# A change to a kernel

A Trainium2 kernel in raw Bass. Each change is traced through the code before it is run; then its result is given, and at the end why.

## The inputs

The reference program's inputs, by name, type and shape:

~~~text
L0_attn_x: float32 [4, 1024, 128]
L0_attn_Wq: float32 [128, 128]
L0_attn_bq: float32 [128]
L0_attn_Wk: float32 [128, 128]
L0_attn_bk: float32 [128]
L0_attn_Wv: float32 [128, 128]
L0_attn_bv: float32 [128]
L0_ffn_Wqkv: float32 [6, 128, 3072]
L0_ffn_q_scale: float32 [6, 64]
L0_ffn_k_scale: float32 [6, 64]
L0_ffn_Wo: float32 [6, 1024, 128]
L0_ffn_ln_g: float32 [6, 128]
L0_ffn_ln_b: float32 [6, 128]
L0_ffn_W1: float32 [6, 128, 682]
L0_ffn_b1: float32 [6, 682]
L0_ffn_W2: float32 [6, 341, 128]
L0_ffn_b2: float32 [6, 128]
L0_c: float32 [4, 128]
L0_wmod: float32 [128, 768]
~~~

## The kernel

This version passes the check below. Parts that the changes do not touch are left out, as marked.

~~~python
from contextlib import ExitStack
import concourse.bass as bass
from concourse import mybir
F32 = mybir.dt.float32
BF16 = mybir.dt.bfloat16
F32R = mybir.dt.float32r
ALU = mybir.AluOpType
ACT = mybir.ActivationFunctionType
AX = mybir.AxisListType
P = 128
B, S, D = 4, 1024, 128
DEPTH, HEADS, DH, WIN = 6, 16, 64, 32
INNER = HEADS * DH
DFF = int(D * 4 * 2 / 3)
QK_SCALE = 8.0
TOK = B * S
TILES = TOK // P
TPB = S // P
OCT = 8
PAIRS = OCT // 2
UPT = HEADS // OCT
UNITS = TILES * UPT
UNROLL = 4 * UPT
TPI = UNROLL // UPT
STEPS = DEPTH * UNITS
KEYS = 2 * WIN
PITCH = S + 1
HIST = 1
CH = 3
CW = [P, P, DFF - 2 * P]
BLK = 512
BLOCKS = TOK // BLK
NEG = -1.0e30
LNEPS = 1e-5
PARTS = ((0, 0), (0, 1), (1, 0))
RN_SCALE = 256.0
FFN_BANKS = (4, 6, 7)
SECTIONS = ((0, 0), (1, 0), (0, 1), (1, 1), (2, 0), (2, 1))
HALF = 2 * P
NORMS = ((0, 0), (1, 0), (0, 1), (2, 0), (1, 1), (3, 0), (2, 1), (3, 1))
NORM_AT = {bw: n for n, bw in enumerate(NORMS)}
def block_at(step, place):
    b = step // UNROLL - 2
    return b if step % UNROLL == place and 0 <= b < DEPTH * BLOCKS else None
def renewed_at(step, place):
    layer = (step - place) // UNITS
    return layer if (step - place) % UNITS == 0 and 0 < layer < DEPTH else None
def is_unit(n):
    return 0 <= n < STEPS
def build(nc, x, w_attn, b_qk, b_v, Wqkv, Wo, W1, W2, cols, b1_cols, gains, c_t, wmod, rot_tab, out):
    ctx = ExitStack()
    with ctx:
        def sb(name, shape, dt=F32):
            return ctx.enter_context(nc.sbuf_tensor(name, shape, dt))
        def sem(name):
            return ctx.enter_context(nc.semaphore(name))
        psum = ctx.enter_context(nc.psum_tensor("psum", [P, 8, 512], F32))
        bank = [psum[:, i, :] for i in range(8)]
# ... lines 59 to 77 left out
        sq = sb("sq", [P, 2 * OCT, DH])
        yT = sq[:, :, :].rearrange("p h d -> p (h d)").rearrange("p (h n) -> p h n", n=BLK)
        clamp_c = sb("clamp_c", [P, 2, B])
        rot_raw = sb("rot_raw", [P, TPB, 2, 2, DH])
        rot = sb("rot", [P, TPI, 2, 2, DH])
        qk_gain = sb("qk_gain", [P, DEPTH, 2, 2, DH])
        wqkv = sb("wqkv", [P, 3, INNER])
        whi = sb("whi", [P, 3, INNER], F32R)
        wlo = sb("wlo", [P, 3, INNER], F32R)
        wparts = (whi, wlo)
        wo = sb("wo", [P, INNER // P, D])
        wo_next = sb("wo_next", [P, INNER // P, D])
        w1 = sb("w1", [P, 2 * DFF])
        w2 = sb("w2", [P, CH, D])
        b1_col = sb("b1_col", [P, DEPTH, 2, CH])
        vec_cols = sb("vec_cols", [P, 3, DEPTH])
        lng_col, lnb_col, b2_col = (vec_cols[:, i, :] for i in range(3))
        xtok = sb("xtok", [P, TILES, D])
        xs_in = sb("xs_in", [P, B * PITCH])
        x_mid = sb("x_mid", [P, B * PITCH])
        xsh = sb("xsh", [P, 2, HALF])
        xhi = sb("xhi", [P, TPI, P], F32R)
        xlo = sb("xlo", [P, TPI, P], F32R)
        xparts = (xhi, xlo)
# ... lines 102 to 120 left out
        aoT = sb("aoT", [P, 2, HEADS // 2, P])
# ... lines 122 to 135 left out
        names = """xhi_ready projq_ready projk_ready x_first x_in small_in const_in gain_in ones_ready id_zero id_ready mask_ready pad_ready
            silu_step silu_ready wide_ready modp_ready mod_ready gap_ready clamp_step
            gst_step gmv_ready gve_step grstd_ready gxn_ready gtr_ready gh_ready gq_ready gqk_ready gv_ready gvt_step gvs_ready
            gs_ready gm_step gm_ready ge_ready gt_ready gte_a gte_d go_ready gri_step gx_ready gout_ready
            wqkv_in wo_in w1_in w2_in
            sqq_ready sqk_ready ssq_ready ssk_ready sg_ready ln_ready rn_ready rotq_ready rotk_ready add_ready qkr_ready trq_ready trk_ready seed_ready bits_set
            q_ready qk_ready sim_ready max_ready sub_ready p_ready pt_ready pts_ready vp_ready vs_ready pv_ready
            ri_ready aot_ready wo_ready x_mid_ready rot_made wo_moved pn_ready xs_ready w_hi w_lo sum_ready
            f_x f_m f_xc f_sq f_v f_ln f_rs f_xn f_xnT f_gate f_a f_gel f_u f_y f_out
            y_ready y_tr yo_ready y_sent""".split()
        s = {n: sem(n) for n in names}
        xsh_in = [sem(f"xsh_in{h}") for h in range(2)]
        vsh_in = [sem(f"vsh_in{k}") for k in range(2 * UPT)]
        block = ctx.enter_context(nc.Block())
        def need(eng, what, value):
            if value > 0:
                eng.wait_ge(s[what], value)
        @block.sync
        def _(sp):
            for b in range(B):
                sp.dma_start(xtok[:, b * TPB:(b + 1) * TPB, :],
                             x[b].rearrange("(t p) d -> p t d", p=P)).then_inc(s["x_in" if b else "x_first"], 16)
            sp.dma_start(wqkv[:, :, :].rearrange("p k n -> p (k n)"), Wqkv[0]).then_inc(s["wqkv_in"], 16)
            sp.dma_start(wo[:, :, :].rearrange("p k n -> p (k n)"), Wo[0]).then_inc(s["wo_in"], 16)
            sp.dma_start(w1[:, :], W1[0]).then_inc(s["w1_in"], 16)
            sp.dma_start(w2[:, :, :].rearrange("p k n -> p (k n)"), W2[0]).then_inc(s["w2_in"], 16)
            def x_half(n):
                if not is_unit(n) or n % 4:
                    return
                k = n // 4
                if n == 0:
                    sp.wait_ge(s["gout_ready"], 2)
                if n == UNROLL:
                    sp.wait_ge(s["gout_ready"], 2 * B)
                need(sp, "xs_ready", k)
                need(sp, "f_out", n // UNROLL - BLOCKS + 1)
                tile = n // UPT % TILES
                col = tile * P + tile // TPB + HIST
                sp.dma_start(xsh[0:64, k % 2, :], xs_in[0:64, col:col + HALF]).then_inc(xsh_in[k % 2], 16)
                sp.dma_start(xsh[64:P, k % 2, :], xs_in[64:P, col - 1:col - 1 + HALF]).then_inc(xsh_in[k % 2], 16)
            def values_shifted(n):
                if not is_unit(n):
                    return
                tp, oc = n // UPT % 2, n % UPT
                need(sp, "vs_ready", n + 1)
                need(sp, "pv_ready", n - 3)
                sp.dma_start(vsh[WIN:P, tp, oc, :], vtok[0:P - WIN, tp, oc, :]).then_inc(vsh_in[n % 4], 16)
                sp.dma_start(vsh[0:WIN, tp, oc, :], vtok[P - WIN:P, 1 - tp, oc, :]).then_inc(vsh_in[n % 4], 16)
            def ffn_fetched(b):
                if b is None:
                    return
                if b == 0:
                    sp.wait_ge(s["pad_ready"], 1)
                need(sp, "x_mid_ready", b * TPI + TPI)
                need(sp, "f_xnT", b)
                col = b % BLOCKS * BLK + b % BLOCKS // 2 + 1
                sp.dma_start(ff_x[0:64], x_mid[0:64, col:col + BLK]).then_inc(s["f_x"], 16)
                sp.dma_start(ff_x[64:P], x_mid[64:P, col - 1:col - 1 + BLK]).then_inc(s["f_x"], 16)
            for step in range(STEPS + 2 * UNROLL):
                x_half(step)
                ffn_fetched(block_at(step, 0))
                values_shifted(step - 4)
            out_v = out.rearrange("b (k t p) d -> (b k) p t d", t=4, p=P)
            for i in range(BLOCKS // 2):
                for h in range(2):
                    sp.wait_ge(s["yo_ready"], i * 2 + h + 1)
                    sp.dma_start(out_v[i * 2 + h], yout[:, h, :, :]).then_inc(s["y_sent"], 16)
            sp.wait_ge(s["y_sent"], 16 * BLOCKS)
        @block.gpsimd
        def _(pool):
# ... lines 206 to 233 left out
            def global_inverse(n):
                pool.wait_ge(s["gmv_ready"], n + 1)
                pool.tensor_tensor(vare[:, :], mv[:, :, 1], eps_row[:, :], ALU.add).then_inc(s["gve_step"], 1)
                pool.wait_ge(s["gve_step"], n + 1)
                pool.tensor_tensor(rstd[:, :], vare[:, :], minus_half[:, :], ALU.pow).then_inc(s["grstd_ready"], 1)
            def weights_low(layer, k):
                w, oc = SECTIONS[k]
                part = (slice(None), w, slice(oc * 512, oc * 512 + 512))
                pool.wait_ge(s["w_hi"], layer * len(SECTIONS) + k + 1)
                pool.tensor_tensor(wlo[part], wqkv[part], whi[part].bitcast(F32), ALU.subtract).then_inc(s["w_lo"], 1)
            global_inverse(0)
            for k in range(len(SECTIONS)):
                weights_low(0, k)
            for n in range(1, 2 * B):
                global_inverse(n)
            pool.wait_ge(s["go_ready"], B * TPB)
            pool.memset(x_mid[:, 0:B * PITCH:PITCH], 0.0).then_inc(s["pad_ready"], 1)
            def rotated(n):
                if not is_unit(n):
                    return
                need(pool, "rotq_ready", n + 1)
                need(pool, "rotk_ready", n + 1)
                need(pool, "qkr_ready", n)
                pool.tensor_tensor(qks[:, :, :], rcos, rsin, ALU.add).then_inc(s["add_ready"], 1)
            def normed(n):
                if not is_unit(n):
                    return
                need(pool, "add_ready", n + 1)
                need(pool, "rn_ready", n + 1)
                need(pool, "trk_ready", n - 1)
                pool.tensor_tensor(qkr[:, n % 2, :, :], qks[:, :, :], rnorm[:, :].unsqueeze(2).to_broadcast([P, 2 * OCT, DH]),
                                   ALU.mult).then_inc(s["qkr_ready"], 1)
            def probabilities(n):
                if not is_unit(n):
                    return
                need(pool, "ri_ready", n + 1)
                need(pool, "pt_ready", n)
                pool.tensor_tensor(probn[:, :, :], prob[:, n % 2, :, :], psumr[:, n % 2, 1, :].unsqueeze(2).to_broadcast([P, OCT, KEYS]),
                                   ALU.mult).then_inc(s["pn_ready"], 1)
            def x_low(n):
                if not is_unit(n) or n % 4:
                    return
                h = n // 4 % 2
                part = (slice(None), slice(2 * h, 2 * h + 2), slice(None))
                pool.wait_ge(s["xhi_ready"], n // 4 + 1)
                pool.tensor_tensor(xlo[part], xsh[:, h, :].rearrange("p (a n) -> p a n", n=P), xhi[part].bitcast(F32),
                                   ALU.subtract).then_inc(s["xs_ready"], 1)
            def rotary_gains(n):
                if not is_unit(n) or n % UPT:
                    return
                tile, layer = n // UPT, n // UNITS
                need(pool, "rotk_ready", n - 6)
                pool.tensor_tensor(rot[:, tile % TPI, :, :, :].rearrange("p k n d -> p (k n d)"),
                                   rot_raw[:, tile % TPB, :, :, :].rearrange("p k n d -> p (k n d)"),
                                   qk_gain[:, layer, :, :, :].rearrange("p k n d -> p (k n d)"), ALU.mult).then_inc(s["rot_made"], 1)
            def low_renewed(layer, *sections):
                if layer is None:
                    return
                for k in sections:
                    weights_low(layer, k)
            def ffn_normed(b):
                if b is None:
                    return
                pool.wait_ge(s["f_rs"], b + 1)
                pool.tensor_tensor(ff_x[:, :], ff_x[:, :], ff_n[:, :], ALU.mult).then_inc(s["f_xn"], 1)
            pool.wait_ge(s["gain_in"], 16 * 2)
            for step in range(STEPS + 2 * UNROLL):
                low_renewed(renewed_at(step, -1), 0, 1)
                low_renewed(renewed_at(step, 0), 2, 3)
                low_renewed(renewed_at(step, 2), 4)
                low_renewed(renewed_at(step, 3), 5)
                ffn_normed(block_at(step, 4))
                x_low(step)
                rotary_gains(step)
                probabilities(step - 5)
                rotated(step - 1)
                normed(step - 1)
        @block.scalar
        def _(act):
            act.preload_act_table_set("natural_log_exp_and_others")
            act.dma_start(c_col[:, :], c_t).then_inc(s["small_in"], 16)
            act.dma_start(wmod_sb[:, :], wmod).then_inc(s["small_in"], 16)
            act.dma_start(wa[:, :, :], w_attn).then_inc(s["small_in"], 16)
            act.dma_start(bqk_col[:, :], b_qk).then_inc(s["small_in"], 16)
            act.dma_start(bv_row[:, :], b_v.to_broadcast([P, D])).then_inc(s["small_in"], 16)
            act.dma_start(rot_raw[:, :, :, :, :], rot_tab).then_inc(s["gain_in"], 16)
            act.dma_start(qk_gain[:, :, :, :, :].rearrange("p l a b d -> p (l a b d)"),
                          gains.to_broadcast([P, DEPTH * 4 * DH])).then_inc(s["gain_in"], 16)
            act.dma_start(vec_cols[:, :, :], cols).then_inc(s["const_in"], 16)
            act.dma_start(b1_col[:, :, :, :], b1_cols).then_inc(s["const_in"], 16)
            act.wait_ge(s["small_in"], 16 * 5)
            act.activation(silu_t[:, 0, :], c_col[:, :], ACT.Exp, scale=-1.0).then_inc(s["silu_step"], 1)
            act.wait_ge(s["modp_ready"], 1)
            act.activation(mod_col[:, :, :], bank[0][:, 0:6 * B].rearrange("p (k b) -> p k b", b=B), ACT.Copy).then_inc(s["modp_ready"], 1)
            act.wait_ge(s["mod_ready"], 1)
            def normed_first(b):
                for half in range(2):
                    act.wait_ge(s["gtr_ready"], NORM_AT[b, 0] * 2 + half + 1)
                    act.activation(hT[:, half * 512:half * 512 + 512], bank[half], ACT.Identity, scale=mod_col[:, 1, b:b + 1],
                                   bias=mod_col[:, 0, b:b + 1]).then_inc(s["gh_ready"], 1)
            def normed_second(b, half):
                act.wait_ge(s["gtr_ready"], NORM_AT[b, 1] * 2 + half + 1)
                col = b * PITCH + HIST + half * 512
                act.activation(xs_in[:, col:col + 512], bank[5 if b == B - 1 and half else 7], ACT.Identity,
                               scale=mod_col[:, 4, b:b + 1], bias=mod_col[:, 3, b:b + 1]).then_inc(s["gout_ready"], 1)
            def projected(b, n):
                dst = (qT, kgT)[n // 2]
                act.wait_ge(s["gq_ready"], b * 4 + n + 1)
                act.activation(dst[:, n % 2 * 512:n % 2 * 512 + 512], bank[2 + n], ACT.Identity,
                               bias=bqk_col[:, n // 2:n // 2 + 1]).then_inc(s["gqk_ready"], 1)
            def exponential_global(b, i):
                n = b * TPB + i
                act.wait_ge(s["gm_ready"], n + 1)
                if n >= 2:
                    act.wait_ge(s["gt_ready"], n - 1)
                    act.wait_ge(s["gri_step"], n - 1)
                act.activation(pg[:, i % 2, :].rearrange("p (a n) -> p a n", a=2), psum[:, i % 2 * 2:i % 2 * 2 + 2, :],
                               ACT.Exp, bias=gmax[:, i % 2, 1:2], scale=float(D) ** -0.5,
                               accum_out=gsum[:, i % 2, 0:1]).then_inc(s["ge_ready"], 1)
            def turned_global(b, i):
                n = b * TPB + i
                act.wait_ge(s["gt_ready"], n + 1)
                act.wait_ge(s["go_ready"], n)
                act.activation(pgT[:, 0:4, :], bank[4].rearrange("p (a n) -> p a n", a=4), ACT.Copy).then_inc(s["gte_a"], 1)
            def weights_high(layer, k):
                w, oc = SECTIONS[k]
                part = (slice(None), w, slice(oc * 512, oc * 512 + 512))
                act.wait_ge(s["wqkv_in"], (layer + 1) * 16)
                need(act, ("projq_ready", "projk_ready", "vp_ready")[w], layer * UNITS - 1 + oc)
                act.activation(whi[part], wqkv[part], ACT.Copy).then_inc(s["w_hi"], 1)
            normed_first(0)
            for n in range(4):
                projected(0, n)
            for b in range(B):
                exponential_global(b, 0)
                exponential_global(b, 1)
# ... lines 370 to 387 left out
            def attended(n):
                if not is_unit(n):
                    return
                tp, oc = n // UPT % 2, n % UPT
                need(act, "pv_ready", n + 1)
                need(act, "wo_ready", n // UPT - 1)
                act.activation(aoT[:, tp, oc * PAIRS:(oc + 1) * PAIRS, :].rearrange("p a (h n) -> p a h n", h=2),
                               psum[:, 6:8, 0:256].rearrange("p h (a n) -> p a h n", n=64), ACT.Copy).then_inc(s["aot_ready"], 1)
            def inverse_norm(n):
                if not is_unit(n):
                    return
                need(act, "sg_ready", n + 1)
                act.activation(lnss[:, :], ssg[:, :], ACT.Ln, scale=RN_SCALE * RN_SCALE).then_inc(s["ln_ready"], 1)
                need(act, "ln_ready", n + 1)
                need(act, "qkr_ready", n)
                act.activation(rnorm[:, :], lnss[:, :], ACT.Exp, scale=-0.5).then_inc(s["rn_ready"], 1)
            def x_high(n):
                if not is_unit(n) or n % 4:
                    return
                k = n // 4
                h = k % 2
                part = (slice(None), slice(2 * h, 2 * h + 2), slice(None))
                act.wait_ge(xsh_in[h], (k // 2 + 1) * 32)
                need(act, "vp_ready", n - 4)
                act.activation(xhi[part], xsh[:, h, :].rearrange("p (a n) -> p a n", n=P), ACT.Copy).then_inc(s["xhi_ready"], 1)
            def square(n, w):
                if not is_unit(n):
                    return
                need(act, ("projq_ready", "projk_ready")[w], n + 1)
                need(act, ("ssq_ready", "ssk_ready")[w], n)
                act.activation(sq[:, w * OCT:(w + 1) * OCT, :], bank[w].rearrange("p (h n) -> p h n", n=DH),
                               ACT.Square).then_inc(s[("sqq_ready", "sqk_ready")[w]], 1)
            def q_turned(n):
                if not is_unit(n):
                    return
                need(act, "trq_ready", n + 1)
                need(act, "sim_ready", n)
                trq = bank[2].rearrange("p (a n) -> p a n", n=WIN)
                act.activation(qbd[0:64, :, :, 0, :].rearrange("p a b n -> p (a b) n"), trq[0:64], ACT.Copy)
                act.activation(qbd[64:P, :, :, 1, :].rearrange("p a b n -> p (a b) n"), trq[64:P], ACT.Copy).then_inc(s["q_ready"], 1)
            def probabilities_turned(n):
                if not is_unit(n):
                    return
                need(act, "pt_ready", n + 1)
                need(act, "pv_ready", n)
                act.activation(probT[:, :, :], bank[4].rearrange("p (a n) -> p a n", a=PAIRS), ACT.Copy).then_inc(s["pts_ready"], 1)
            def values(n):
                if not is_unit(n):
                    return
                need(act, "vp_ready", n + 1)
                if n >= 2:
                    act.wait_ge(vsh_in[(n - 2) % 4], ((n - 2) // 4 + 1) * 32)
                act.activation(vtok[:, n // UPT % 2, n % UPT, :], bank[5], ACT.Copy).then_inc(s["vs_ready"], 1)
            def k_turned(n):
                if not is_unit(n):
                    return
                tp, oc = n // UPT % 2, n % UPT
                turned = bank[2].rearrange("p (a n) -> p a n", a=PAIRS)
                need(act, "trk_ready", n + 1)
                if tp == 1:
                    kept = keep[:, 0:1] if n // UPT % TPB == TPB - 1 else 1.0
                    act.activation(kT[:, oc * PAIRS:(oc + 1) * PAIRS, 0:WIN], turned[:, :, P - WIN:P], ACT.Identity, scale=kept)
                act.activation(kT[:, oc * PAIRS:(oc + 1) * PAIRS, WIN + tp * P:WIN + tp * P + P], turned, ACT.Copy).then_inc(s["qk_ready"], 1)
            def mask_seeded(n):
                if not is_unit(n):
                    return
                if n == 0:
                    act.wait_ge(s["bits_set"], 1)
                need(act, "sub_ready", n)
                entry = 1 if n // UPT % TPB else 0
                act.activation(bank[3].rearrange("p (a k) -> p a k", a=PAIRS),
                               mask[:, entry:entry + 1, :, :].rearrange("p a b k -> p a (b k)").to_broadcast([P, PAIRS, 2 * KEYS]),
                               ACT.Copy).then_inc(s["seed_ready"], 1)
            def exponential(n):
                if not is_unit(n):
                    return
                need(act, "sub_ready", n + 1)
                need(act, "pn_ready", n - 1)
                act.activation(prob[:, n % 2, :, :], sdiff[:, :, :], ACT.Exp).then_inc(s["p_ready"], 1)
            def ffn_square(b):
                if b is None:
                    return
                act.wait_ge(s["f_xc"], b + 1)
                act.activation(ff_n[:, :], ff_x[:, :], ACT.Square).then_inc(s["f_sq"], 1)
            def ffn_inverse(b):
                if b is None:
                    return
                act.wait_ge(s["f_v"], b + 1)
                act.activation(ff_n[:, :], bank[4], ACT.Ln, bias=eps_row[:, 0:1]).then_inc(s["f_ln"], 1)
                act.wait_ge(s["f_ln"], b + 1)
                act.activation(ff_n[:, :], ff_n[:, :], ACT.Exp, scale=-0.5).then_inc(s["f_rs"], 1)
            def ffn_affine(b):
                if b is None:
                    return
                layer = b // BLOCKS
                act.wait_ge(s["f_xn"], b + 1)
                act.activation(ff_n[:, :], ff_x[:, :], ACT.Identity, scale=lng_col[:, layer:layer + 1],
                               bias=lnb_col[:, layer:layer + 1]).then_inc(s["f_xnT"], 1)
# ... lines 486 to 492 left out
                    act.activation(gel[0:w, ch, :], bank[FFN_BANKS[ch]][0:w, :], ACT.Gelu,
                                   bias=b1_col[0:w, b // BLOCKS, 1, ch:ch + 1]).then_inc(s["f_gel"], 1)
                act.preload_act_table_set("natural_log_exp_and_others")
            def weights_fetched(layer):
                if layer is None:
                    return
                act.wait_ge(s["w_lo"], layer * len(SECTIONS))
                need(act, "wo_moved", layer - 1)
                act.dma_start(wqkv[:, :, :].rearrange("p k n -> p (k n)"), Wqkv[layer]).then_inc(s["wqkv_in"], 16)
                act.dma_start(wo_next[:, :, :].rearrange("p k n -> p (k n)"), Wo[layer]).then_inc(s["wo_in"], 16)
            def high_renewed(layer, *sections):
                if layer is None:
                    return
                for k in sections:
                    weights_high(layer, k)
            def output_renewed(layer):
                if layer is None:
                    return
                act.wait_ge(s["wo_in"], layer * 16 + 16)
                act.wait_ge(s["wo_ready"], layer * TILES)
                act.activation(wo[:, :, :], wo_next[:, :, :], ACT.Copy).then_inc(s["wo_moved"], 1)
            def ffn_renewed(layer):
                if layer is None:
                    return
                act.wait_ge(s["f_y"], layer * BLOCKS)
                act.dma_start(w1[:, :], W1[layer]).then_inc(s["w1_in"], 16)
                act.dma_start(w2[:, :, :].rearrange("p k n -> p (k n)"), W2[layer]).then_inc(s["w2_in"], 16)
            act.wait_ge(s["const_in"], 16 * 2)
            act.preload_act_table_set("natural_log_exp_and_others")
            for step in range(STEPS + 2 * UNROLL):
                weights_fetched(renewed_at(step, -8))
                output_renewed(renewed_at(step, 6))
                high_renewed(renewed_at(step, -1), 0, 1)
                high_renewed(renewed_at(step, 0), 2, 3)
                high_renewed(renewed_at(step, 2), 4)
                high_renewed(renewed_at(step, 3), 5)
                ffn_renewed(renewed_at(step, 15))
                ffn_square(block_at(step, 2))
                mask_seeded(step - 3)
                x_high(step)
                k_turned(step - 3)
                exponential(step - 4)
# ... lines 535 to 545 left out
        def _(pe):
# ... lines 547 to 557 left out
            def norm_turn(b, which, half):
                n = NORM_AT[b, which]
                out = bank[half]
                if which:
                    out = bank[5 if b == B - 1 and half else 7]
                    if half == 0:
                        pe.wait_ge(s["gvt_step"], 2 * min(b + 2, B))
                        pe.wait_ge(s["gout_ready"], 2 * b)
                    elif b < B - 1:
                        pe.wait_ge(s["gout_ready"], 2 * b + 1)
                pe.wait_ge(s["gxn_ready"], n + 1)
                for i in range(4):
                    mm = pe.transpose(out[:, i * P:(i + 1) * P], xn[:, half * 4 + i, :], ident[:, :])
                mm.then_inc(s["gtr_ready"], 1)
            def project_global(b, k):
                pe.wait_ge(s["gh_ready"], b * 2 + 2)
                for n in (2 * k, 2 * k + 1):
                    pe.matmul(bank[2 + n], wa[:, k, :], hT[:, n % 2 * 512:n % 2 * 512 + 512], start=True, stop=True).then_inc(s["gq_ready"], 1)
            def project_values(b):
                pe.wait_ge(s["gx_ready"], b * TPB)
                pe.wait_ge(s["gout_ready"], max(2 * (b - 1), 0))
                for half in range(2):
                    for i in range(4):
                        t = half * 4 + i
                        mm = pe.matmul(bank[6 + half][:, i * D:(i + 1) * D], hT[:, t * P:(t + 1) * P], wa[:, 2, :], start=True, stop=True)
                    mm.then_inc(s["gv_ready"], 1)
            def scores_global(b, i):
                n = b * TPB + i
                pe.wait_ge(s["gqk_ready"], b * 4 + 4)
                if n >= 2:
                    pe.wait_ge(s["ge_ready"], n - 1)
                for half in range(2):
                    mm = pe.matmul(bank[i % 2 * 2 + half], qT[:, i * P:(i + 1) * P], kgT[:, half * 512:half * 512 + 512],
                                   start=True, stop=True)
                mm.then_inc(s["gs_ready"], 1)
            def turn_global(b, i):
                n = b * TPB + i
                pe.wait_ge(s["ge_ready"], n + 1)
                pe.wait_ge(s["gte_a"], n)
                pe.wait_ge(s["gte_d"], n)
                for k in range(TPB):
                    mm = pe.transpose(bank[4 + k // 4][:, k % 4 * P:k % 4 * P + P], pg[:, i % 2, k * P:(k + 1) * P], ident[:, :])
                mm.then_inc(s["gt_ready"], 1)
            def attend_global(b, i):
                n = b * TPB + i
                pe.wait_ge(s["gte_a"], n + 1)
                pe.wait_ge(s["gte_d"], n + 1)
                pe.wait_ge(s["gx_ready"], n)
                pe.wait_ge(s["gvs_ready"], b * 2 + 2)
                for k in range(TPB):
                    mm = pe.matmul(bank[6][:, 0:D], pgT[:, k, :], vg[:, k, :], start=(k == 0), stop=(k == TPB - 1))
                mm.then_inc(s["go_ready"], 1)
# ... lines 610 to 632 left out
                    project_global(b + 1, 1)
                    project_values(b + 1)
            for half in range(2):
                norm_turn(B - 1, 1, half)
            def project(out, n, w):
                ti, oc = n // UPT % TPI, n % UPT
                if n % UNITS < UPT:
                    pe.wait_ge(s["w_lo"], n // UNITS * len(SECTIONS) + ((0, 1), (2, 3), (4, 5))[oc if w < 2 else 2][w if w < 2 else oc] + 1)
                for k, (xp, wp_) in enumerate(PARTS):
                    mm = pe.matmul(out, xparts[xp][:, ti, :], wparts[wp_][:, w, oc * 512:(oc + 1) * 512], start=(k == 0), stop=(k == 2))
                return mm
            def projection(n, w):
                if not is_unit(n):
                    return
                if n % 4 == 0:
                    pe.wait_ge(s["xs_ready"], n // 4 + 1)
                need(pe, ("rotq_ready", "rotk_ready")[w], n)
                project(bank[w], n, w).then_inc(s[("projq_ready", "projk_ready")[w]], 1)
            def scores(n):
                if not is_unit(n):
# ... lines 653 to 664 left out
            def turn_q(n):
                if not is_unit(n):
                    return
                need(pe, "qkr_ready", n + 1)
                need(pe, "qk_ready", n)
                for a in range(PAIRS):
                    mm = pe.transpose(bank[2][:, a * P:(a + 1) * P], qkr[:, n % 2, 2 * a:2 * a + 2, :].rearrange("p h n -> p (h n)"), ident[:, :])
                mm.then_inc(s["trq_ready"], 1)
            def turn_k(n):
                if not is_unit(n):
                    return
                need(pe, "q_ready", n + 1)
                for a in range(PAIRS):
                    mm = pe.transpose(bank[2][:, a * P:(a + 1) * P], qkr[:, n % 2, OCT + 2 * a:OCT + 2 * a + 2, :].rearrange("p h n -> p (h n)"),
                                      ident[:, :])
                mm.then_inc(s["trk_ready"], 1)
# ... lines 681 to 691 left out
            def value_projection(n):
                if not is_unit(n):
                    return
                need(pe, "vs_ready", n)
                if n % 2:
                    need(pe, "x_mid_ready", (n - 4 + 1) // UPT)
                project(bank[5], n, 2).then_inc(s["vp_ready"], 1)
            def attend(n, ffn_in_67):
                if not is_unit(n):
# ... lines 701 to 716 left out
            def output(n):
                if not is_unit(n) or n % UPT == 0:
                    return
                tp, tile = n // UPT % 2, n // UPT
                need(pe, "aot_ready", n + 1)
                need(pe, "vs_ready", min(n + 4, STEPS))
                need(pe, "x_mid_ready", tile)
                if tile % TILES == 0:
                    pe.wait_ge(s["wo_moved"] if tile else s["wo_in"], tile // TILES if tile else 16)
                for k in range(HEADS // 2):
                    mm = pe.matmul(bank[5][:, 0:P], wo[:, k, :], aoT[:, tp, k, :],
                                   start=(k == 0), stop=(k == HEADS // 2 - 1))
                mm.then_inc(s["wo_ready"], 1)
            def ffn_mean(b):
                if b is None:
                    return
                pe.wait_ge(s["f_x"], b * 32 + 32)
                need(pe, "f_out", b)
                need(pe, "pts_ready", min(b * UNROLL + 2 * UNROLL - 5 + 1, STEPS))
                pe.matmul(bank[4], mean_mat[:, :], ff_x[:, :], start=True, stop=True).then_inc(s["f_m"], 1)
            def ffn_variance(b):
                if b is None:
                    return
                pe.wait_ge(s["f_sq"], b + 1)
                need(pe, "pts_ready", min(b * UNROLL + 2 * UNROLL + 2 - 5 + 1, STEPS))
                pe.matmul(bank[4], mean_mat[:, :], ff_n[:, :], start=True, stop=True).then_inc(s["f_v"], 1)
# ... lines 743 to 761 left out
            def ffn_down(b):
                if b is None:
                    return
                pe.wait_ge(s["w2_in"], b // BLOCKS * 16 + 16)
                pe.wait_ge(s["f_u"], b * CH + CH)
                need(pe, "pts_ready", min((b + 2) * UNROLL, STEPS))
                for ch in range(CH):
                    mm = pe.matmul(bank[4], w2[0:CW[ch], ch, :], gel[0:CW[ch], ch, :], start=(ch == 0), stop=(ch == CH - 1))
                mm.then_inc(s["f_y"], 1)
# ... lines 771 to 799 left out
        def _(dve):
# ... lines 801 to 812 left out
            def global_normed(b):
                n = norms_done[0]
                dve.wait_ge(s["gmv_ready"], n + 1)
                dve.wait_ge(s["grstd_ready"], n + 1)
                dve.wait_ge(s["gtr_ready"], n * 2)
                for i in range(TPB):
                    ins = dve.tensor_scalar(xn[:, i, :], xtok[:, b * TPB + i, :], mv[:, i, 0:1], rstd[:, i:i + 1], ALU.subtract, ALU.mult)
                ins.then_inc(s["gxn_ready"], 1)
                norms_done[0] += 1
# ... lines 822 to 833 left out
            def clamp(dst, src, tmp):
                dve.tensor_scalar(tmp[0], src, 0.0, 2.0, ALU.is_ge, ALU.mult).then_inc(s["clamp_step"], 1)
                dve.scalar_tensor_tensor(out=tmp[1], in0=src, scalar=-1.0, in1=src, op0=ALU.mult, op1=ALU.max).then_inc(s["clamp_step"], 1)
                steps[0] += 2
                dve.wait_ge(s["clamp_step"], steps[0])
                dve.tensor_scalar(tmp[1], tmp[1], 0.25, None, ALU.max).then_inc(s["clamp_step"], 1)
                steps[0] += 1
                dve.wait_ge(s["clamp_step"], steps[0])
                return dve.scalar_tensor_tensor(out=dst, in0=tmp[0], scalar=-1.0, in1=tmp[1], op0=ALU.add, op1=ALU.mult)
# ... lines 843 to 864 left out
            def row_max(b, i):
                n = b * TPB + i
                dve.wait_ge(s["gs_ready"], n + 1)
                dve.tensor_reduce(gmax[:, i % 2, 0:1], psum[:, i % 2 * 2:i % 2 * 2 + 2, :], AX.XY, ALU.max, negate=True).then_inc(s["gm_step"], 1)
                dve.wait_ge(s["gm_step"], n + 1)
                dve.tensor_scalar(gmax[:, i % 2, 1:2], gmax[:, i % 2, 0:1], float(D) ** -0.5, None, ALU.mult).then_inc(s["gm_ready"], 1)
            def turned_global(b, i):
                n = b * TPB + i
                dve.wait_ge(s["gt_ready"], n + 1)
                dve.wait_ge(s["go_ready"], n)
                dve.tensor_copy(pgT[:, 4:8, :], bank[5].rearrange("p (a n) -> p a n", a=4)).then_inc(s["gte_d"], 1)
            def inverse_global(b, i):
                n = b * TPB + i
                dve.wait_ge(s["ge_ready"], n + 1)
                if n >= 2:
                    dve.wait_ge(s["gx_ready"], n - 1)
                dve.reciprocal(gsum[:, i % 2, 1:2], gsum[:, i % 2, 0:1]).then_inc(s["gri_step"], 1)
            def updated(b, i):
                n = b * TPB + i
                dve.wait_ge(s["gri_step"], n + 1)
                dve.wait_ge(s["go_ready"], n + 1)
                xt = xtok[:, n, :]
                dve.scalar_tensor_tensor(out=xt, in0=bank[6][:, 0:D], scalar=gsum[:, i % 2, 1:2], in1=xt,
                                         op0=ALU.mult, op1=ALU.add).then_inc(s["gx_ready"], 1)
# ... lines 889 to 918 left out
            def square_sum(n, w):
                if not is_unit(n):
                    return
                need(dve, ("sqq_ready", "sqk_ready")[w], n + 1)
                need(dve, "sg_ready", n)
                dve.tensor_reduce(ssq[:, w * OCT:(w + 1) * OCT, 0], sq[:, w * OCT:(w + 1) * OCT, :], AX.X,
                                  ALU.add).then_inc(s[("ssq_ready", "ssk_ready")[w]], 1)
            def guarded(n):
                if not is_unit(n):
                    return
                need(dve, "ssq_ready", n + 1)
                need(dve, "ssk_ready", n + 1)
                need(dve, "ln_ready", n)
                dve.tensor_reduce(ssg[:, :], ssq[:, :, :], AX.X, ALU.max).then_inc(s["sg_ready"], 1)
            def rotation(n, w):
                if not is_unit(n):
                    return
                H = DH // 2
# ... lines 937 to 941 left out
                def table(k, lo, size):
                    return rot[:, ti, k, w, lo:lo + size].unsqueeze(1).to_broadcast([P, OCT, size])
# ... lines 944 to 947 left out
            def residual(n):
                if not is_unit(n) or n % UPT == 0:
                    return
                tile = n // UPT % TILES
                col = tile * P + tile // TPB
                need(dve, "wo_ready", n // UPT + 1)
                dve.tensor_tensor(x_mid[:, col + 1:col + 1 + P], bank[5][:, 0:P], xs_in[:, col + HIST:col + HIST + P],
                                  ALU.add).then_inc(s["x_mid_ready"], 1)
            def probability_sum(n):
                if not is_unit(n):
                    return
                need(dve, "p_ready", n + 1)
                need(dve, "pn_ready", n - 1)
                dve.tensor_reduce(psumr[:, n % 2, 0, :], prob[:, n % 2, :, :], AX.X, ALU.add).then_inc(s["sum_ready"], 1)
            def inverse_sum(n):
                if not is_unit(n):
                    return
                need(dve, "sum_ready", n + 1)
                dve.reciprocal(psumr[:, n % 2, 1, :], psumr[:, n % 2, 0, :]).then_inc(s["ri_ready"], 1)
            def row_maximum(n):
                if not is_unit(n):
                    return
                need(dve, "sim_ready", n + 1)
                dve.tensor_reduce(nmax[:, :], bank[3].rearrange("p (a k) -> p a k", k=KEYS), AX.X, ALU.max,
                                  negate=True).then_inc(s["max_ready"], 1)
            def below_maximum(n):
                if not is_unit(n):
                    return
                need(dve, "max_ready", n + 1)
                need(dve, "p_ready", n)
                dve.tensor_tensor(sdiff[:, :, :], bank[3].rearrange("p (a k) -> p a k", k=KEYS),
                                  nmax[:, :].unsqueeze(2).to_broadcast([P, OCT, KEYS]), ALU.add).then_inc(s["sub_ready"], 1)
            def ffn_centred(b):
                if b is None:
                    return
                dve.wait_ge(s["f_m"], b + 1)
                dve.tensor_tensor(ff_x[:, :], ff_x[:, :], bank[4], ALU.subtract).then_inc(s["f_xc"], 1)
            def ffn_gated(b):
                if b is None:
                    return
                for ch in range(CH):
                    w = CW[ch]
                    dve.wait_ge(s["f_a"], b * CH + ch + 1)
                    dve.scalar_tensor_tensor(out=gel[0:w, ch, :], in0=bank[FFN_BANKS[ch]][0:w, :],
                                             scalar=b1_col[0:w, b // BLOCKS, 0, ch:ch + 1], in1=gel[0:w, ch, :],
                                             op0=ALU.add, op1=ALU.mult).then_inc(s["f_u"], 1)
            def ffn_out(b):
                if b is None:
                    return
                layer, kb = b // BLOCKS, b % BLOCKS
                dve.wait_ge(s["f_y"], b + 1)
                col = kb * BLK + kb // 2 + 1
                dve.scalar_tensor_tensor(out=xs_in[:, col:col + BLK], in0=bank[4], scalar=b2_col[:, layer:layer + 1],
                                         in1=x_mid[:, col:col + BLK], op0=ALU.add, op1=ALU.add).then_inc(s["f_out"], 1)
            dve.wait_ge(s["const_in"], 16 * 2)
            for step in range(STEPS + 2 * UNROLL):
# ... lines 1004 to 1016 left out
            for i in range(BLOCKS // 2):
                for h in range(2):
                    n = i * 2 + h
                    dve.wait_ge(s["f_out"], DEPTH * BLOCKS)
                    need(dve, "y_tr", i * 2)
                    dve.tensor_scalar(yT[:, h, :], xs_in[:, n * BLK + i + HIST:n * BLK + i + HIST + BLK], mod_col[:, 5, i:i + 1], None,
                                      ALU.mult).then_inc(s["y_ready"], 1)
                for h in range(2):
                    n = i * 2 + h
                    dve.wait_ge(s["y_tr"], n + 1)
                    need(dve, "y_sent", i * 32)
                    dve.tensor_tensor(yout[:, h, :, :], bank[h].rearrange("p (a d) -> p a d", a=4),
                                      xtok[:, n * 4:n * 4 + 4, :], ALU.add).then_inc(s["yo_ready"], 1)
def rotary_tables():
    import numpy as np
    f = np.float32
    half = np.arange(0, DH, 2, dtype=f)
    inv_freq = (f(1.0) / np.power(f(10000.0), half / f(DH))).astype(f)
    t = np.arange(S, dtype=f)
    freqs = (t[:, None] * inv_freq[None, :]).astype(f)
    base = ((half + f(0.4 * DH)) / f(1.4 * DH)).astype(f)
    power = ((t - f(S // 2)) / f(WIN // 2)).astype(f)
    scale = np.power(base[None, :].astype(np.float64), power[:, None]).astype(f)
    cos, sin = np.cos(freqs.astype(np.float64)).astype(f), np.sin(freqs.astype(np.float64)).astype(f)
    tab = np.zeros((S, 2, 2, DH), f)
    for n, m in enumerate((scale * f(QK_SCALE * RN_SCALE), (f(1.0) / scale) * f(RN_SCALE))):
        tab[:, 0, n, :] = np.concatenate([cos * m, cos * m], -1)
        tab[:, 1, n, :] = np.concatenate([-sin * m, sin * m], -1)
    return np.ascontiguousarray(tab.reshape(TPB, P, 2, 2, DH).transpose(1, 0, 2, 3, 4))
def kernel(**inputs):
# ... lines 1047 to 1076 left out
    for name, v in data.items():
        v = _np.ascontiguousarray(v)
        arrays[name + "_dram"] = v
        args.append(nc.dram_tensor(name + "_dram", v.shape, _mybir.dt.from_np(v.dtype), kind="ExternalInput").ap())
    o = nc.dram_tensor("out_0_dram", (B, S, D), F32, kind="ExternalOutput").ap()
# ... lines 1082 to 1085 left out
~~~

## The check

Each version is built for the chip and then run in the instruction-level simulator with its race detector on. The run must end, and the outputs must be finite and agree with the reference within bounds. A version can fail by a data race, a semaphore race, a deadlock, NaN or inf, wrong values, a read of memory that it has not written, or a refusal by the build. The simulator fills memory that was never written with NaN and refuses most reads of bytes that still belong to an earlier tile.

## Change 1, to the kernel above

~~~diff
--- before.py
+++ after.py
@@ -81,18 +81,23 @@
         rot_raw = sb("rot_raw", [P, TPB, 2, 2, DH])
         rot = sb("rot", [P, TPI, 2, 2, DH])
         qk_gain = sb("qk_gain", [P, DEPTH, 2, 2, DH])
-        wqkv = sb("wqkv", [P, 3, INNER])
-        whi = sb("whi", [P, 3, INNER], F32R)
-        wlo = sb("wlo", [P, 3, INNER], F32R)
+        def shared(name, shape):
+            with nc.sbuf_tensor(name, shape, F32) as t:
+                return t
+        wraw, wlo, whi, xkept = [], [], [], []
+        for k, name in enumerate(("xback", "xtok")):
+            wraw.append(shared(f"wraw{k}", [P, 3, INNER]))
+            xkept.append(shared(name, [P, TILES, D]))
+            wlo.append(sb(f"wlo{k}", [P, 3, INNER], F32R))
+            whi.append(sb(f"whi{k}", [P, 3, INNER], F32R))
+        xback, xtok = xkept
         wparts = (whi, wlo)
-        wo = sb("wo", [P, INNER // P, D])
-        wo_next = sb("wo_next", [P, INNER // P, D])
+        wo = [sb(f"wo{k}", [P, INNER // P, D]) for k in range(2)]
         w1 = sb("w1", [P, 2 * DFF])
         w2 = sb("w2", [P, CH, D])
         b1_col = sb("b1_col", [P, DEPTH, 2, CH])
         vec_cols = sb("vec_cols", [P, 3, DEPTH])
         lng_col, lnb_col, b2_col = (vec_cols[:, i, :] for i in range(3))
-        xtok = sb("xtok", [P, TILES, D])
         xs_in = sb("xs_in", [P, B * PITCH])
         x_mid = sb("x_mid", [P, B * PITCH])
         xsh = sb("xsh", [P, 2, HALF])
@@ -140,9 +145,9 @@
             wqkv_in wo_in w1_in w2_in
             sqq_ready sqk_ready ssq_ready ssk_ready sg_ready ln_ready rn_ready rotq_ready rotk_ready add_ready qkr_ready trq_ready trk_ready seed_ready bits_set
             q_ready qk_ready sim_ready max_ready sub_ready p_ready pt_ready pts_ready vp_ready vs_ready pv_ready
-            ri_ready aot_ready wo_ready x_mid_ready rot_made wo_moved pn_ready xs_ready w_hi w_lo sum_ready
+            ri_ready aot_ready wo_ready x_mid_ready rot_made pn_ready xs_ready w_hi w_lo sum_ready
             f_x f_m f_xc f_sq f_v f_ln f_rs f_xn f_xnT f_gate f_a f_gel f_u f_y f_out
-            y_ready y_tr yo_ready y_sent""".split()
+            x_sent x_back y_ready y_tr yo_ready y_sent""".split()
         s = {n: sem(n) for n in names}
         xsh_in = [sem(f"xsh_in{h}") for h in range(2)]
         vsh_in = [sem(f"vsh_in{k}") for k in range(2 * UPT)]
@@ -155,10 +160,19 @@
             for b in range(B):
                 sp.dma_start(xtok[:, b * TPB:(b + 1) * TPB, :],
                              x[b].rearrange("(t p) d -> p t d", p=P)).then_inc(s["x_in" if b else "x_first"], 16)
-            sp.dma_start(wqkv[:, :, :].rearrange("p k n -> p (k n)"), Wqkv[0]).then_inc(s["wqkv_in"], 16)
-            sp.dma_start(wo[:, :, :].rearrange("p k n -> p (k n)"), Wo[0]).then_inc(s["wo_in"], 16)
+            sp.dma_start(wraw[0][:, :, :].rearrange("p k n -> p (k n)"), Wqkv[0]).then_inc(s["wqkv_in"], 16)
+            sp.dma_start(wo[0][:, :, :].rearrange("p k n -> p (k n)"), Wo[0]).then_inc(s["wo_in"], 16)
             sp.dma_start(w1[:, :], W1[0]).then_inc(s["w1_in"], 16)
             sp.dma_start(w2[:, :, :].rearrange("p k n -> p (k n)"), W2[0]).then_inc(s["w2_in"], 16)
+            for b in range(B):
+                sp.wait_ge(s["gx_ready"], (b + 1) * TPB)
+                sp.dma_start(out[b].rearrange("(t p) d -> p t d", p=P), xtok[:, b * TPB:(b + 1) * TPB, :]).then_inc(s["x_sent"], 16)
+            def x_restored():
+                sp.wait_ge(s["x_sent"], 16 * B)
+                sp.wait_ge(s["vp_ready"], (DEPTH - 1) * UNITS)
+                sp.wait_ge(s["projk_ready"], (DEPTH - 1) * UNITS)
+                for b in range(B):
+                    sp.dma_start(xback[:, b * TPB:(b + 1) * TPB, :], out[b].rearrange("(t p) d -> p t d", p=P)).then_inc(s["x_back"], 16)
             def x_half(n):
                 if not is_unit(n) or n % 4:
                     return
@@ -195,6 +209,8 @@
                 x_half(step)
                 ffn_fetched(block_at(step, 0))
                 values_shifted(step - 4)
+                if step == (DEPTH - 1) * UNITS + UNROLL:
+                    x_restored()
             out_v = out.rearrange("b (k t p) d -> (b k) p t d", t=4, p=P)
             for i in range(BLOCKS // 2):
                 for h in range(2):
@@ -238,9 +254,9 @@
                 pool.tensor_tensor(rstd[:, :], vare[:, :], minus_half[:, :], ALU.pow).then_inc(s["grstd_ready"], 1)
             def weights_low(layer, k):
                 w, oc = SECTIONS[k]
-                part = (slice(None), w, slice(oc * 512, oc * 512 + 512))
+                raw, hi, lo = (t[layer % 2][:, w, oc * 512:oc * 512 + 512] for t in (wraw, whi, wlo))
                 pool.wait_ge(s["w_hi"], layer * len(SECTIONS) + k + 1)
-                pool.tensor_tensor(wlo[part], wqkv[part], whi[part].bitcast(F32), ALU.subtract).then_inc(s["w_lo"], 1)
+                pool.tensor_tensor(lo, raw, hi.bitcast(F32), ALU.subtract).then_inc(s["w_lo"], 1)
             global_inverse(0)
             for k in range(len(SECTIONS)):
                 weights_low(0, k)
@@ -286,11 +302,6 @@
                 pool.tensor_tensor(rot[:, tile % TPI, :, :, :].rearrange("p k n d -> p (k n d)"),
                                    rot_raw[:, tile % TPB, :, :, :].rearrange("p k n d -> p (k n d)"),
                                    qk_gain[:, layer, :, :, :].rearrange("p k n d -> p (k n d)"), ALU.mult).then_inc(s["rot_made"], 1)
-            def low_renewed(layer, *sections):
-                if layer is None:
-                    return
-                for k in sections:
-                    weights_low(layer, k)
             def ffn_normed(b):
                 if b is None:
                     return
@@ -298,16 +309,16 @@
                 pool.tensor_tensor(ff_x[:, :], ff_x[:, :], ff_n[:, :], ALU.mult).then_inc(s["f_xn"], 1)
             pool.wait_ge(s["gain_in"], 16 * 2)
             for step in range(STEPS + 2 * UNROLL):
-                low_renewed(renewed_at(step, -1), 0, 1)
-                low_renewed(renewed_at(step, 0), 2, 3)
-                low_renewed(renewed_at(step, 2), 4)
-                low_renewed(renewed_at(step, 3), 5)
                 ffn_normed(block_at(step, 4))
                 x_low(step)
                 rotary_gains(step)
                 probabilities(step - 5)
                 rotated(step - 1)
                 normed(step - 1)
+                for k in range(len(SECTIONS)):
+                    layer = renewed_at(step, k * UNROLL + UNROLL + 7 - UNITS)
+                    if layer is not None:
+                        weights_low(layer, k)
         @block.scalar
         def _(act):
             act.preload_act_table_set("natural_log_exp_and_others")
@@ -357,10 +368,9 @@
                 act.activation(pgT[:, 0:4, :], bank[4].rearrange("p (a n) -> p a n", a=4), ACT.Copy).then_inc(s["gte_a"], 1)
             def weights_high(layer, k):
                 w, oc = SECTIONS[k]
-                part = (slice(None), w, slice(oc * 512, oc * 512 + 512))
+                raw, hi = (t[layer % 2][:, w, oc * 512:oc * 512 + 512] for t in (wraw, whi))
                 act.wait_ge(s["wqkv_in"], (layer + 1) * 16)
-                need(act, ("projq_ready", "projk_ready", "vp_ready")[w], layer * UNITS - 1 + oc)
-                act.activation(whi[part], wqkv[part], ACT.Copy).then_inc(s["w_hi"], 1)
+                act.activation(hi, raw, ACT.Copy).then_inc(s["w_hi"], 1)
             normed_first(0)
             for n in range(4):
                 projected(0, n)
@@ -496,21 +506,14 @@
             def weights_fetched(layer):
                 if layer is None:
                     return
-                act.wait_ge(s["w_lo"], layer * len(SECTIONS))
-                need(act, "wo_moved", layer - 1)
-                act.dma_start(wqkv[:, :, :].rearrange("p k n -> p (k n)"), Wqkv[layer]).then_inc(s["wqkv_in"], 16)
-                act.dma_start(wo_next[:, :, :].rearrange("p k n -> p (k n)"), Wo[layer]).then_inc(s["wo_in"], 16)
-            def high_renewed(layer, *sections):
-                if layer is None:
-                    return
-                for k in sections:
-                    weights_high(layer, k)
-            def output_renewed(layer):
-                if layer is None:
-                    return
-                act.wait_ge(s["wo_in"], layer * 16 + 16)
-                act.wait_ge(s["wo_ready"], layer * TILES)
-                act.activation(wo[:, :, :], wo_next[:, :, :], ACT.Copy).then_inc(s["wo_moved"], 1)
+                if layer == 1:
+                    act.wait_ge(s["x_sent"], 16 * B)
+                    act.wait_ge(s["gxn_ready"], 2 * B)
+                need(act, "vp_ready", (layer - 1) * UNITS)
+                need(act, "projk_ready", (layer - 1) * UNITS)
+                need(act, "wo_ready", (layer - 1) * TILES)
+                act.dma_start(wraw[layer % 2][:, :, :].rearrange("p k n -> p (k n)"), Wqkv[layer]).then_inc(s["wqkv_in"], 16)
+                act.dma_start(wo[layer % 2][:, :, :].rearrange("p k n -> p (k n)"), Wo[layer]).then_inc(s["wo_in"], 16)
             def ffn_renewed(layer):
                 if layer is None:
                     return
@@ -520,12 +523,11 @@
             act.wait_ge(s["const_in"], 16 * 2)
             act.preload_act_table_set("natural_log_exp_and_others")
             for step in range(STEPS + 2 * UNROLL):
-                weights_fetched(renewed_at(step, -8))
-                output_renewed(renewed_at(step, 6))
-                high_renewed(renewed_at(step, -1), 0, 1)
-                high_renewed(renewed_at(step, 0), 2, 3)
-                high_renewed(renewed_at(step, 2), 4)
-                high_renewed(renewed_at(step, 3), 5)
+                weights_fetched(renewed_at(step, UNROLL - UNITS))
+                for k in range(len(SECTIONS)):
+                    layer = renewed_at(step, k * UNROLL + UNROLL + 6 - UNITS)
+                    if layer is not None:
+                        weights_high(layer, k)
                 ffn_renewed(renewed_at(step, 15))
                 ffn_square(block_at(step, 2))
                 mask_seeded(step - 3)
@@ -636,10 +638,11 @@
                 norm_turn(B - 1, 1, half)
             def project(out, n, w):
                 ti, oc = n // UPT % TPI, n % UPT
-                if n % UNITS < UPT:
-                    pe.wait_ge(s["w_lo"], n // UNITS * len(SECTIONS) + ((0, 1), (2, 3), (4, 5))[oc if w < 2 else 2][w if w < 2 else oc] + 1)
+                layer = n // UNITS
+                if n % UNITS == 0:
+                    pe.wait_ge(s["w_lo"], (layer + 1) * len(SECTIONS))
                 for k, (xp, wp_) in enumerate(PARTS):
-                    mm = pe.matmul(out, xparts[xp][:, ti, :], wparts[wp_][:, w, oc * 512:(oc + 1) * 512], start=(k == 0), stop=(k == 2))
+                    mm = pe.matmul(out, xparts[xp][:, ti, :], wparts[wp_][layer % 2][:, w, oc * 512:(oc + 1) * 512], start=(k == 0), stop=(k == 2))
                 return mm
             def projection(n, w):
                 if not is_unit(n):
@@ -722,9 +725,9 @@
                 need(pe, "vs_ready", min(n + 4, STEPS))
                 need(pe, "x_mid_ready", tile)
                 if tile % TILES == 0:
-                    pe.wait_ge(s["wo_moved"] if tile else s["wo_in"], tile // TILES if tile else 16)
+                    pe.wait_ge(s["wo_in"], tile // TILES * 16 + 16)
                 for k in range(HEADS // 2):
-                    mm = pe.matmul(bank[5][:, 0:P], wo[:, k, :], aoT[:, tp, k, :],
+                    mm = pe.matmul(bank[5][:, 0:P], wo[tile // TILES % 2][:, k, :], aoT[:, tp, k, :],
                                    start=(k == 0), stop=(k == HEADS // 2 - 1))
                 mm.then_inc(s["wo_ready"], 1)
             def ffn_mean(b):
@@ -1025,8 +1028,9 @@
                     n = i * 2 + h
                     dve.wait_ge(s["y_tr"], n + 1)
                     need(dve, "y_sent", i * 32)
+                    dve.wait_ge(s["x_back"], 16 * B)
                     dve.tensor_tensor(yout[:, h, :, :], bank[h].rearrange("p (a d) -> p a d", a=4),
-                                      xtok[:, n * 4:n * 4 + 4, :], ALU.add).then_inc(s["yo_ready"], 1)
+                                      xback[:, n * 4:n * 4 + 4, :], ALU.add).then_inc(s["yo_ready"], 1)
 def rotary_tables():
     import numpy as np
     f = np.float32
~~~

### Trace

1. The diff in order.
 - Buffers: `wraw`, `wlo`, `whi` become two slots. `wraw{k}` and `xback`/`xtok` are allocated and released, so they overlap `wlo{k}`/`whi{k}`. `wo` becomes a two-entry list and `wo_next` goes.
 - Semaphores: `wo_moved` goes; `x_sent` and `x_back` come.
 - SP: new loads, four stores of `xtok` to `out`, and `x_restored` at step 328.
 - Pool: `weights_low` works in slot `layer % 2` at new steps.
 - Act: `weights_high` loses its wait on readers; `weights_fetched` has new waits and a new step; `output_renewed` is removed.
 - PE: `project` has one `w_lo` wait per layer; `output` waits on `wo_in`.
 - DVE: the last add reads `xback` after `x_back` 64.

2. Layout. `wraw0` is 3*1024*4 = 12288 bytes, `xback` 32*128*4 = 16384, `wlo0` 12288 and `whi0` 12288. The first three start together, so `wraw0` is exactly `wlo0`, and `xback` also covers the first 4096 bytes of `whi0`. Slot 1 has the same shape with `xtok`. The group shrinks from 53248 to 49152 bytes, so space closes. How the builder treats a handle used after its release is not printed.

3. Does the in-place subtraction damage anything? `weights_low` writes `wlo` over `raw` element for element, on identical addresses. Act's read of that section finished before `w_hi`. Sections are disjoint. `whi` starts at byte 12288 of the slot. This closes.

4. Layer 1 refill over `xtok`. `renewed_at(step, -56)` gives layer 1 at step 8. Act waits for `x_sent` 64 (all stores read) and `gxn_ready` 8 (all normalisations read). Each store waited for `gx_ready` 8, 16, 24, 32, after the last update of its slice. The statistics lines are left out, but the normalisation consumes `mv`. `whi[1]`, which overlaps the tail of `xtok`, is written by act at step 14, after these waits. Closed.

5. Refill of slot 0 for layer 2, at step 72. The readers are PE matmuls of units 0..63. Act waits for `vp_ready` 64 and `projk_ready` 64. The q projections have no wait of their own; `x_high` already relies on `vp_ready` alone for the release of both halves, and the Trainium skill's TensorE page says matmuls complete in program order. Last fetch: layer 5 at step 264, waiting 256 and 256. `wo_ready` 32 at step 72 is reachable, since the old `output_renewed` met that value at step 70. Closed.

6. Renewal steps. For layer 1, act runs sections at 14, 22, 30, 38, 46, 54 and Pool at 15, 23, 31, 39, 47, 55. PE needs `w_lo` 12 at unit 64. For layer 5 act ends at 310 and unit 320 follows. `wqkv_in` 32 is waited by act itself before it issues the third load, so that count is unambiguous.

7. SP blocks on `gx_ready` 32 before its main loop. Is anything in the global phase fed by that loop? The printed global lines wait on no `xsh_in`, `vsh_in` or `f_x`. There is no cycle visible.

8. `x_restored` at step 328 waits for `vp_ready` 320 and `projk_ready` 320. Layer 4 held slot 0 and is finished; layer 5 uses slot 1. The read of `out` follows `x_sent` 64. Final stores into `out` follow `yo_ready`, which follows DVE's `x_back` 64. Closed; `xback` is written before it is read.

9. `wo_in`. Old code: the load for layer 1 was issued at step 56, long after PE waited for 16, and act waited for `layer * 16 + 16` at step 70 before the next load. Now nobody but PE waits on `wo_in`: `pe.wait_ge(s["wo_in"], tile // TILES * 16 + 16)` at `output(1)`, `output(65)` and so on. Is that wait ordered before the next load's increments?
 - Act issues layer 1's `wo[1]` load at the top of step 8. `need(act, "wo_ready", 0)` does nothing.
 - `output(1)` needs `aot_ready` 2 and `vs_ready` 5. The old section steps put the value projection near step n + 3, so `values(4)` falls at act step 7 and `values(5)`, which would imply that `output(1)` ran, at step 8, after the load. The act and PE loop lines between are left out, so this offset is inferred.
 - No printed act wait before step 8 implies that PE passed its `wo_in` 16.

10. The same case at layer 1. Its `wo[1]` load came from step 8. At step 72 act waits for `wo_ready` 32, meaning outputs up to unit 63, and issues layer 2's load on the same semaphore. PE's wait for 32 stands before `output(65)`, a later tile, so `wo_ready` 32 does not cover it. Increments 17..32 from layer 1 and 33..48 from layer 2 can both count toward this wait.

11. Does queue order save it? The Trainium skill's DMA page says completion is not FIFO per issuing engine, and that two DMAs in flight sharing one semaphore can satisfy a wait before the first has fully landed. Act's wait for `x_sent` gives some physical order to layer 0's load, since SP stored after it. For layer 1 act waits only for `wqkv_in` 32, which belongs to the load issued before `wo[1]`. The 64-step gap makes the data old in practice, but no wait orders it. The existing split into `xsh_in` and `vsh_in` semaphores separates exactly such overlapping loads.

12. Operand legality: Pool touches SBUF only, DMA touches SBUF and `out` only, and matmul weights keep the F32R type and shape. These close.

13. Weighing. Aliasing, refill and residual restoration close on their waits. What remains is `wo_in`: the next layer's load may increment it while PE's wait for the previous one is still unordered. Values would most likely be right, so the detector's semaphore rule would be met first. The uncertainty is whether unprinted loop order supplies the missing edge, or the detector accepts queue order. The forecast is a semaphore race.

Verdict before the run: it fails with a semaphore race (chance of passing: 42 in 100).

### Result

The version failed with a semaphore race.

~~~text
SemaphoreRace: PE (I-28079) waits for semaphore $144 wo_in >= 32, which can be met by Activation (I-7717) (incremented it to 32) and also by Activation (I-9908) (incremented it to 48): on hardware the wait may pass after either.
~~~

## Trying a fix

Steps 9 to 11 found it. PE (I-28079) is the `wo_in` 32 wait before `output(65)`; Activation's I-7717 and I-9908 are layer 1's and layer 2's `wo` loads, reaching 32 and 48. A repair must order every `wo` load after its predecessor's completion, and one act wait covers all five.

~~~diff
--- before.py
+++ after.py
@@ -513,4 +513,5 @@
                 need(act, "projk_ready", (layer - 1) * UNITS)
                 need(act, "wo_ready", (layer - 1) * TILES)
+                act.wait_ge(s["wo_in"], layer * 16)
                 act.dma_start(wraw[layer % 2][:, :, :].rearrange("p k n -> p (k n)"), Wqkv[layer]).then_inc(s["wqkv_in"], 16)
                 act.dma_start(wo[layer % 2][:, :, :].rearrange("p k n -> p (k n)"), Wo[layer]).then_inc(s["wo_in"], 16)
~~~

Act now sees `wo_in` 16, 32, 48, 64 and 80 before issuing loads 1 to 5, so each later increment follows all those that PE's wait counts. The awaited load was issued at startup or 64 steps earlier and needs nothing further, so no cycle appears. `wqkv_in` already has such act waits. The remaining risk is a fault hidden in the aliased slots or the round trip through `out`; their printed waits appear to close. Chance of passing: 84 in 100.

The patched version passed the check.

The run confirms that a wait for the preceding load before each later `wo` load clears the race; the patched version was not run on a chip. It cures the fault. "Must" in the try is too strict: ordering each `wo` load after PE's own wait for the preceding count would also have been enough. The wait also stands ahead of the `wqkv` load, which does not need it, so the overlap of either load with an unfinished `wo` load is given up. That `wqkv_in` "already has such act waits" is likely for layer 0, whose section calls are left out.

## Why change 1 failed

An increment that a wait does not count is safe if it is ordered after that wait, or after the increments that the wait counted; it can race when it has neither order, as here. Before the change PE waited on `wo_in` only for layer 0 and on `wo_moved` afterwards, while act itself waited for each later count before the next load. After it, act issues layer 2's load once it has seen `wo_ready` 32, which PE raises before its wait for `wo_in` 32, and with no wait for layer 1's `wo` load. On a chip a stale read is possible but, with 64 steps between the loads, unlikely.

The trace in hindsight. The forecast was right, and by the real cause. Steps 10 and 11 decided it, and for layers 1 and 2 they hold. Step 9 rested partly on left-out loop lines: its doubt about the wait for 16 is not named by the message, and act's new wait for 16 before layer 1's load covers it anyway. The result settles step 13's doubt for layers 1 and 2: no unprinted order supplies the missing edge. Two inexact phrases changed nothing: step 1's one `w_lo` wait per layer is one count, waited for in the q, k and v projections of the layer's first unit, and the DMAs of step 12 also read the input tensors in DRAM. The patched version also bears out that the aliasing, refills and `x_restored` of steps 2 to 8 pass the check in the simulator.

To carry over. When successive loads raise one semaphore and a consumer waits on it directly for a count that leaves out the next load, as after the removal of a copy step that did the waiting, check that the next load on that semaphore waits for proof that the consumer passed its wait or that the previous load has landed, not merely that the target buffer is free.
